# Four graph-attention layers over 4096 nodes with source lists and dense fallback

A Trainium2 kernel in Tile, and a series of changes to it. Each change is traced through the code, then its result is given.

The kernel runs four graph-attention layers over 4096 nodes, with targets in 32 tiles of 128 and blocks of 512. Early blocks of a layer are swept densely over all source tiles, while later tiles visit the first four source tiles and then only listed sources, whose feature rows `nc.gpsimd.indirect_dma_start` fetches from a DRAM table through index columns in `index[T]`. Each listed tile has `SHARED[T]` columns for all its targets and `QUADS[T]` sets of four columns, one per group of 32 targets, with mask bytes kept in `mlist`. `run` drives a software pipeline of fetch, begin, weigh and multiply with leads `LEAD = (0, 2, 3, 6)`, and between steps resumes generators for row projection and list building. Tile derives the waits from traced accesses, and a flag for overfull lists or an empty row starts `dense_layers`.

## The inputs

The reference program's inputs, by name, type and shape:

~~~text
x: float32 [4096, 256]
adj: int32 [4096, 4096]
L0_gnn_W: float32 [256, 256]
L0_gnn_b_W: float32 [256]
L0_gnn_a_vec: float32 [512]
L0_gnn_b_a: float32 [1]
L1_gnn_W: float32 [256, 256]
L1_gnn_a: float32 [512, 1]
L2_gnn_W: float32 [4, 256, 64]
L2_gnn_a: float32 [4, 128]
L3_gnn_W: float32 [256, 256]
L3_gnn_a: float32 [512, 1]
L3_gnn_wtrans: float32 [512, 256]
~~~

## The kernel

This version passes the check below. Parts that the changes do not touch are left out, as marked.

~~~python
from contextlib import ExitStack
import concourse.bass as bass
import concourse.tile as tile
from concourse import mybir
from concourse.masks import make_identity
from concourse._compat import with_exitstack
F32 = mybir.dt.float32
F16 = mybir.dt.float16
BF16 = mybir.dt.bfloat16
U8 = mybir.dt.uint8
I32 = mybir.dt.int32
AF = mybir.ActivationFunctionType
ALU = mybir.AluOpType
AX = mybir.AxisListType
PSUM = bass.MemoryType.PSUM
P = 128
N = 4096
D = 256
NT = N // P
IB = 512
NIB = N // IB
IT = IB // P
CH = 4
NCH = NT // CH
SLOPE = 0.2
EPS = 1e-5
HEADS, DH = 4, 64
@with_exitstack
def dense_layers(ctx: ExitStack, tc: tile.TileContext, a: dict, out: bass.AP):
    nc = tc.nc
    const = ctx.enter_context(tc.tile_pool(name="const", bufs=1))
    gpool = ctx.enter_context(tc.tile_pool(name="g", bufs=1))
    wpool = ctx.enter_context(tc.tile_pool(name="w", bufs=2))
    prep = ctx.enter_context(tc.tile_pool(name="prep", bufs=1))
    mpool = ctx.enter_context(tc.tile_pool(name="mask", bufs=10))
    work = ctx.enter_context(tc.tile_pool(name="work", bufs=6))
    rows = ctx.enter_context(tc.tile_pool(name="rows", bufs=2))
    small = ctx.enter_context(tc.tile_pool(name="small", bufs=2))
    dram = ctx.enter_context(tc.tile_pool(name="dram", bufs=1, space=bass.MemoryType.DRAM))
    ps_acc = ctx.enter_context(tc.tile_pool(name="ps_acc", bufs=5, space=PSUM))
    ps_tp = ctx.enter_context(tc.tile_pool(name="ps_tp", bufs=1, space=PSUM))
    ps_mm = ctx.enter_context(tc.tile_pool(name="ps_mm", bufs=2, space=PSUM))
    ident = const.tile([P, P], F32, name="ident")
    make_identity(nc, ident)
    ones = const.tile([P, P], F32, name="ones")
    nc.gpsimd.memset(ones, 1.0)
    neghalf = const.tile([P, IT], F32, name="neghalf")
    nc.gpsimd.memset(neghalf, -0.5)
    mask_d = [dram.tile([P, NT, IB], U8, name=f"mask_d{ib}", tag=f"mask_d{ib}") for ib in range(NIB)]
    x_d = [
        [dram.tile([IB, D], F32, name=f"x{l}_d{ib}", tag=f"x{l}_d{ib}") for ib in range(NIB)]
        for l in range(3)
    ]
    def block_rows(ap):
        return ap.rearrange("(c p) d -> p c d", p=P)
    def x_rows(l, ib):
        if l == 0:
            return block_rows(a["x"][ib * IB : (ib + 1) * IB, :])
        return block_rows(x_d[l - 1][ib])
    def load_mask(l, ib, c, stage):
        m = mpool.tile([P, CH, IB], U8, name=f"m_{l}_{ib}_{c}", tag="m")
# ... lines 62 to 64 left out
        raw = stage.tile([P, CH, IB], I32, name=f"raw_{ib}_{c}", tag="raw")
# ... lines 66 to 76 left out
    def weights(l):
        L = Layer()
# ... lines 79 to 81 left out
        L.w = wpool.tile([P, 2, ncols], F32, name=f"w{l}", tag="w")
        L.bias = None
        if l == 2:
# ... lines 85 to 89 left out
            wt = prep.tile([DH, HEADS, D], F32, name="wt2", tag="wt")
            nc.sync.dma_start(wt, a["L2_WT"].rearrange("h o i -> o h i"))
            av = prep.tile([DH, HEADS, 2], F32, name="av2", tag="av")
            nc.sync.dma_start(av, a["L2_av"])
            ps = ps_mm.tile([P, 2, 2 * HEADS], F32, name="wa2", tag="mm")
# ... lines 95 to 117 left out
        wt = prep.tile([P, 2, D], F32, name=f"wt{l}", tag="wt")
        nc.sync.dma_start(wt, a[srcT].rearrange("(c p) i -> p c i", p=P))
        av = prep.tile([P, 2, 2], F32, name=f"av{l}", tag="av")
        nc.sync.dma_start(av, a[f"L{l}_av"])
        ps = ps_mm.tile([P, 2, 2], F32, name=f"wa{l}", tag="mm")
# ... lines 123 to 139 left out
        if l == 0:
            L.bias = prep.tile([1, D + 2], F32, name="bias0", tag="bias")
            nc.sync.dma_start(L.bias[:, 0:D], a["L0_bW_row"])
            ba = prep.tile([1, 1], F32, name="ba0", tag="ba")
            nc.sync.dma_start(ba, a["L0_ba"])
            bc = prep.tile([P, 2], F32, name="bc0", tag="bc")
            nc.sync.dma_start(bc, a["L0_bW_col"])
            pb = ps_mm.tile([1, 2], F32, name="pb0", tag="mm")
# ... lines 148 to 154 left out
    def node_tiles(L, gc_pool):
        l, H = L.l, L.heads
        tags = (("ga",), ("gb",), ("ga",), ("gb", "gc"))[l]
        L.g = []
        for tag in tags:
            g = (gc_pool if tag == "gc" else gpool).tile(
                [P, NT, D + 1 if tag == "gc" else D + HEADS], F32, name=f"g{l}_{tag}", tag=tag
            )
            L.g.append(g)
        L.st = small.tile([P, NT, 2 * H], F32, name=f"st{l}", tag="st")
        L.c = small.tile([P, NT, H], F32, name=f"c{l}", tag="c")
        L.hs = small.tile([P, 2, NT], F32, name=f"hs{l}", tag="hs")
    def project(L, ib, xb):
        l, H = L.l, L.heads
        mv = small.tile([P, IT, 2], F32, name=f"mv_{l}_{ib}", tag="mv")
        for it in range(IT):
            st6 = small.tile([P, 6], F32, name=f"st6_{l}_{ib}_{it}", tag="st6")
            nc.vector.bn_stats(st6, xb[:, it, :])
            nc.vector.bn_aggr(mv[:, it, :], st6)
        rstd = small.tile([P, IT], F32, name=f"rstd_{l}_{ib}", tag="rstd")
        nc.vector.tensor_scalar(rstd, mv[:, :, 1], EPS, None, op0=ALU.add)
        nc.gpsimd.tensor_tensor(rstd, rstd, neghalf, op=ALU.pow)
        for it in range(IT):
            jt = ib * IT + it
            z = rows.tile([P, D], F32, name=f"z_{l}_{jt}", tag="z")
# ... lines 180 to 183 left out
            tp = ps_tp.tile([P, 2, P], F32, name=f"hTp_{l}_{jt}", tag="tp")
            for c in range(2):
                nc.tensor.transpose(tp[:, c, :], z[:, c * P : (c + 1) * P], ident)
            hT = rows.tile([P, 2, P], F32, name=f"hT_{l}_{jt}", tag="hT")
# ... lines 188 to 191 left out
            for k in range(2 if l == 3 else 1):
                n = D if k else D + 2 * H
                ps = ps_mm.tile([P, n], F32, name=f"pj_{l}_{jt}_{k}", tag="mm")
# ... lines 195 to 220 left out
    def column_sums(L):
        L.sums = []
        hs = small.tile([P, 2, 1], F32, name=f"hsum_{L.l}", tag="hsum", bufs=1)
        nc.vector.tensor_reduce(hs, L.hs, AX.X, ALU.add)
        for k in range(len(L.g)):
            ps = ps_mm.tile([P, D], F32, name=f"cs_{L.l}_{k}", tag="mm")
# ... lines 227 to 234 left out
            s = small.tile([P, D + 1], F32, name=f"sum_{L.l}_{k}", tag=f"sum{k}", bufs=1)
            nc.scalar.copy(s[:, 0:D], ps)
            nc.gpsimd.memset(s[:, D : D + 1], float(N))
            if L.bias is not None:
                pb = ps_mm.tile([P, D], F32, name=f"csb_{L.l}", tag="mm")
# ... lines 240 to 244 left out
    def target_rows(L, ib):
        grow = rows.tile([P, L.heads, IB], F32, name=f"grow_{L.l}_{ib}", tag="grow")
        for h in range(L.heads):
            ps = ps_mm.tile([P, IT, P], F32, name=f"sT_{L.l}_{ib}_{h}", tag="mm")
# ... lines 249 to 257 left out
    def weight(L, jt, h, grow, m):
        p = work.tile([P, IB], F32, name=f"p_{L.l}_{h}_{jt}", tag="p")
        op = ALU.min if L.l == 3 and h == 1 else ALU.max
        nc.vector.scalar_tensor_tensor(
            p, grow[:, h, :], L.c[:, jt, h : h + 1], m[:, jt % CH, :], op0=op, op1=ALU.mult
        )
        return p
    def attend(L, ib, h, grow, masks):
        accs = [
            ps_acc.tile([P, D + 1], F32, name=f"acc_{L.l}_{ib}_{h}_{it}", tag="acc")
# ... lines 268 to 280 left out
    def attend_heads(L, ib, grow, masks):
        accs = [
            ps_acc.tile([P, IB], F32, name=f"acc_{L.l}_{ib}_{k}", tag="acc") for k in range(3)
# ... lines 284 to 303 left out
    def elu_add(dst, y, x, name):
        n = rows.tile([P, D], F32, name=f"n_{name}", tag="elu_n", bufs=1)
        nc.vector.tensor_scalar(n, y, 0.0, None, op0=ALU.min)
        e = rows.tile([P, D], F32, name=f"ee_{name}", tag="elu_e", bufs=1)
        nc.scalar.activation(e, n, AF.Exp)
        nc.vector.tensor_sub(y, y, n)
        nc.vector.tensor_add(y, y, x)
        nc.vector.scalar_tensor_tensor(dst, e, -1.0, y, op0=ALU.add, op1=ALU.add)
    def heads_end(L, ib, accs, xb, xn):
        o = rows.tile([P, 3, IB], F32, name=f"o_{ib}", tag="o", bufs=1)
        for k in range(3):
            nc.scalar.copy(o[:, k, :], accs[k])
        for it in range(IT):
            tp = ps_tp.tile([P, 3, P], F32, name=f"oT_{ib}_{it}", tag="tp")
            for k in range(3):
                nc.tensor.transpose(tp[:, k, :], o[:, k, it * P : (it + 1) * P], ident)
            rz = small.tile([P, HEADS], F32, name=f"rz_{ib}_{it}", tag="rz4")
# ... lines 321 to 331 left out
    def attend_end(L, ib, h, accs, xb, xn):
        u = f"{L.l}_{ib}_{h}"
        for it in range(IT):
            acc = accs[it]
            y = rows.tile([P, D + 1], F32, name=f"y_{u}_{it}", tag="y")
            empty = small.tile([P, 1], F32, name=f"empty_{u}_{it}", tag="empty")
            nc.vector.tensor_scalar(empty, acc[:, D : D + 1], 0.0, None, op0=ALU.is_equal)
            nc.vector.scalar_tensor_tensor(y, L.sums[h], empty, acc, op0=ALU.mult, op1=ALU.add)
            rz = small.tile([P, 1], F32, name=f"rz_{u}_{it}", tag="rz")
# ... lines 341 to 354 left out
    def run_layer(L, nxt, stage):
# ... lines 356 to 358 left out
        for ib in range(NIB):
            xb = rows.tile([P, IT, D], F32, name=f"xb_{l}_{ib}", tag="xb")
            nc.sync.dma_start(xb, x_rows(l, ib))
            xn = rows.tile([P, IT, D], F32, name=f"xn_{l}_{ib}", tag="xn", bufs=1)
# ... lines 363 to 366 left out
            else:
                for h in range(L.heads):
                    attend_end(L, ib, h, attend(L, ib, h, grow, masks), xb, xn)
            dst = out[ib * IB : (ib + 1) * IB, :] if l == 3 else x_d[l][ib]
            nc.gpsimd.dma_start(block_rows(dst), xn)
            if nxt is not None:
                project(nxt, ib, xn)
    def next_layer(l, gc_pool=None):
        L = weights(l)
        node_tiles(L, gc_pool)
        return L
    L0 = next_layer(0)
    for ib in range(NIB):
        xb = rows.tile([P, IT, D], F32, name=f"xb_in_{ib}", tag="xb")
        nc.sync.dma_start(xb, x_rows(0, ib))
        project(L0, ib, xb)
    with tc.tile_pool(name="stage", bufs=2) as stage:
# ... lines 384 to 387 left out
    with tc.tile_pool(name="gc", bufs=1) as gc_pool:
# ... lines 389 to 391 left out
DP = CH
JT = NT - DP
TS0 = IT
DENSE = (4, 2, 1, 1)
ORDER = (None, (0, 4, 1, 5, 2, 6, 3, 7), (0, 4, 5, 6, 7, 2, 1, 3), (0, 2, 3, 4, 5, 6, 7, 1))
LISTED0 = 48
GR = 4
GP = P // GR
QUADS = (0,) * IT + (2,) * IT + (1,) * (NT - 2 * IT)
SHARED = (0,) * IT + (4, 3, 2, 2, 5, 5, 4, 4, 4, 4, 4, 3, 3, 3, 3, 3, 2, 3, 2, 2, 2, 2, 2, 2, 2, 2, 2, 1)
CAPS = tuple(GR * q + s for q, s in zip(QUADS, SHARED))
MAXCAP = max(CAPS)
OFFS = [sum(QUADS[:T]) + sum(SHARED[:T]) for T in range(NT + 1)]
NLIST = OFFS[NT]
BASE = 1 << 14
HALF = N // 2
LH = (1, 1, HEADS, 2)
PART = (D + 2, D + 2, DH + 2, D + 2)
GW = tuple(h * p for h, p in zip(LH, PART))
MW = IB // 4
MASKS_IN = {1: (2, False), 2: (1, False), 3: (1, True)}
FRONT = tuple(MW * ((l, False) in MASKS_IN.values()) for l in range(4))
TW = tuple(FRONT[l] + GW[l] + MW * ((l, True) in MASKS_IN.values()) for l in range(4))
LEAD = (0, 2, 3, 6)
@with_exitstack
def list_layers(ctx: ExitStack, tc: tile.TileContext, a: dict, out: bass.AP, flag):
    nc = tc.nc
    const = ctx.enter_context(tc.tile_pool(name="s_const", bufs=1))
    keep = ctx.enter_context(tc.tile_pool(name="s_keep", bufs=1))
    work = ctx.enter_context(tc.tile_pool(name="s_work", bufs=7))
    rows = ctx.enter_context(tc.tile_pool(name="s_rows", bufs=2))
    small = ctx.enter_context(tc.tile_pool(name="s_small", bufs=4))
    dram = ctx.enter_context(tc.tile_pool(name="s_dram", bufs=1, space=bass.MemoryType.DRAM))
    ps_acc = ctx.enter_context(tc.tile_pool(name="s_acc", bufs=6, space=PSUM))
    ps_mm = ctx.enter_context(tc.tile_pool(name="s_mm", bufs=2, space=PSUM))
    ident = const.tile([P, P], F32, name="s_ident")
    make_identity(nc, ident)
    ones = const.tile([P, P], F32, name="s_ones")
    nc.gpsimd.memset(ones, 1.0)
    eps = const.tile([P, 1], F32, name="s_eps")
    nc.gpsimd.memset(eps, EPS)
    minus = const.tile([P, 1], F32, name="s_minus")
    nc.gpsimd.memset(minus, -1.0)
    nc.scalar.preload_act_table_set("natural_log_exp_and_others")
    onesb = const.tile([P, P], F16, name="s_onesb")
    nc.gpsimd.memset(onesb, 1.0)
    tri = const.tile([P, P], F16, name="s_tri")
    nc.gpsimd.affine_select(
        tri, onesb, pattern=[[1, P]], compare_op=ALU.is_gt, fill=0.0, base=0, channel_multiplier=-1
    )
    nc.gpsimd.affine_select(
        tri, tri, pattern=[[1, P]], compare_op=ALU.not_equal, fill=-float(BASE), base=0, channel_multiplier=-1
    )
    places = const.tile([P, NT - TS0], F32, name="places")
    for T in range(TS0, NT):
        nc.gpsimd.memset(places[:, T - TS0 : T - TS0 + 1], float(2 * BASE + P * SHARED[T]))
    x = keep.tile([P, NT, D], F32, name="x")
    mpre = keep.tile([P, DP, N], U8, name="mpre")
    mlist = keep.tile([P, NLIST, P], U8, name="mlist")
    den0 = keep.tile([P, NT], F32, name="den0")
    over = keep.tile([P, NT - TS0], F32, name="over")
    table = [dram.tile([N + 1, TW[l]], F32, name=f"table{l}", tag=f"table{l}") for l in range(4)]
    mask_t = {
        b: dram.tile([N + 1, IB], U8, name=f"mask_t{b}", tag=f"mask_t{b}")
        for b in range(NIB)
        if b not in MASKS_IN
    }
    def table_rows(t, jt):
        r0 = jt // CH * CH * P
        r0 += 1 if r0 >= HALF else 0
        return t[r0 : r0 + CH * P, :].rearrange("(p k) d -> p k d", k=CH)
    def feature_rows(l, jt):
        return table_rows(table[l], jt)[:, :, FRONT[l] : FRONT[l] + GW[l]]
    def mask_rows(b, jt):
        if b not in MASKS_IN:
            return table_rows(mask_t[b], jt)
        l, behind = MASKS_IN[b]
        c0 = FRONT[l] + GW[l] if behind else 0
        return table_rows(table[l], jt)[:, :, c0 : c0 + MW].bitcast(U8)
    class Layer:
        pass
    layers = {}
    def weights(l, pool, prep, q):
        L = layers[l] = Layer()
# ... lines 476 to 478 left out
        L.w = pool.tile([P, 2, ncols], F32, name=f"s_w{l}", tag=f"s_w{l}")
        L.s = small.tile([P, NT, L.H], F32, name=f"s_s{l}", tag=f"s_s{l % 2}", bufs=1)
        L.ready = [False] * NT
        L.bias = None
        L.table = table[l]
        L.made = False
        L.making = make_weights(L, pool, prep, q)
        return L
    def make_weights(L, pool, prep, q):
        l = L.l
        if l == 2:
# ... lines 490 to 494 left out
            wt = prep.tile([DH, HEADS, D], F32, name="s_wt2", tag="wt")
            q.dma_start(wt, a["L2_WT"].rearrange("h o i -> o h i"))
            av = prep.tile([DH, HEADS, 2], F32, name="s_av2", tag="av")
            q.dma_start(av, a["L2_av"])
            yield 15.0
            ps = ps_mm.tile([P, 2, 2 * HEADS], F32, name="s_wa2", tag="mm")
# ... lines 501 to 529 left out
        wt = prep.tile([P, 2, D], F32, name=f"s_wt{l}", tag="wt")
        q.dma_start(wt, a[srcT].rearrange("(c p) i -> p c i", p=P))
        av = prep.tile([P, 2, 2], F32, name=f"s_av{l}", tag="av")
        q.dma_start(av, a[f"L{l}_av"])
        if l == 0:
            L.bias = prep.tile([1, D + 2], F32, name="s_bias0", tag="s_bias")
            q.dma_start(L.bias[:, 0:D], a["L0_bW_row"])
            ba = prep.tile([1, 1], F32, name="s_ba0", tag="ba")
            q.dma_start(ba, a["L0_ba"])
            bc = prep.tile([P, 2], F32, name="s_bc0", tag="bc")
            q.dma_start(bc, a["L0_bW_col"])
        yield 15.0
        ps = ps_mm.tile([P, 2, 2], F32, name=f"s_wa{l}", tag="mm")
# ... lines 543 to 558 left out
        if l == 0:
            pb = ps_mm.tile([1, 2], F32, name="s_pb0", tag="mm")
# ... lines 561 to 566 left out
            pb = ps_mm.tile([P, D + 2], F32, name="s_pbb", tag="mm")
            nc.tensor.matmul(pb, lhsT=ones[0:1, :], rhs=L.bias, start=True, stop=True)
            L.bias = const.tile([P, D + 3], F32, name="s_bias_all")
# ... lines 570 to 575 left out
    clock = [0.0]
    def push(queue, work, delay=0.0):
        queue.append([work, clock[0] + delay])
    def pump(queue, n, width=1, force=False):
        k = 0
        while n and k < min(width, len(queue)):
            if queue[k][1] > clock[0] and not force:
                k += 1
                continue
            n -= 1
            try:
                queue[k][1] = clock[0] + (next(queue[k][0]) or 0.0)
            except StopIteration:
                queue.pop(k)
    def ensure(done):
        while not done():
            assert posts
            pump(posts, 1, force=True)
    stored = [-1] * NT
    def node_rows(L, T0):
# ... lines 596 to 599 left out
        mv = small.tile([P, 2, 2], F32, name=f"s_mv_{u}", tag="mv")
        for k, T in enumerate(tiles):
            st6 = small.tile([P, 6], F32, name=f"s_st6_{u}_{k}", tag="st6")
# ... lines 603 to 605 left out
        r = small.tile([P, 3, 2], F32, name=f"s_r_{u}", tag="r")
# ... lines 607 to 609 left out
        for k, T in enumerate(tiles):
            z = rows.tile([P, D], F32, name=f"s_z_{u}_{k}", tag="z", bufs=4)
# ... lines 612 to 621 left out
        for k, T in enumerate(tiles):
            tp = ps_mm.tile([P, 2, P], F32, name=f"s_tp_{u}_{k}", tag="mm")
            for c in range(2):
                nc.tensor.transpose(tp[:, c, :], zs[k][:, c * P : (c + 1) * P], ident)
            hT = rows.tile([P, 2, P], F32, name=f"s_hT_{u}_{k}", tag="hT")
# ... lines 627 to 638 left out
    def rows_of(L, pool):
        def f(T):
            if T < DP:
                return L.pre[:, T, :]
            return pool.tile([P, GW[L.l]], F32, name=f"s_g_{L.l}_{T}", tag="gout", bufs=3)
        return f
    def project(L, T, g, hT, r):
        l, H, n = L.l, L.H, L.part
        u = f"{l}_{T}"
        re = small.tile([P, H], F32, name=f"s_re_{u}", tag=f"re{H}")
        parts = g.rearrange("p (h n) -> p h n", h=H)
        for k in range(2 if l == 3 else 1):
            cols = D if k else D + 3 * H
            ps = ps_mm.tile([P, cols], F32, name=f"s_pj_{u}_{k}", tag="mm")
# ... lines 653 to 690 left out
    def list_constants(pool):
        place = pool.tile([P, P, JT // 2], F16, name="place")
# ... lines 693 to 696 left out
        lists = pool.tile([P, GR * top + max(SHARED), JT * IT], F16, name="lists")
# ... lines 698 to 703 left out
        code = pool.tile([P, IT, JT], F16, name="code")
# ... lines 705 to 714 left out
        pure = pool.tile([P, IT * GR, JT + 1], F16, name="pure")
# ... lines 716 to 722 left out
        shared = pool.tile([P, IT, JT + 1], F16, name="shared")
        nc.gpsimd.memset(shared[:, :, 0:1], float(2 * P))
        going = pool.tile([P, IT * GR, JT + 1], F16, name="going")
# ... lines 726 to 728 left out
    def list_sources(ib, seen, pool, consts):
# ... lines 730 to 736 left out
        def places_of(mine, width, name):
            pre = ps_mm.tile([P, width, JT], F32, name=f"pre_{name}_{ib}", tag="mm")
            nc.tensor.matmul(pre, lhsT=tri, rhs=mine[:, :, 1:], start=True, stop=True)
            tot = ps_mm.tile([P, width * (JT + 1)], F32, name=f"tot_{name}_{ib}", tag="mm")
            nc.tensor.matmul(tot, lhsT=onesb, rhs=mine.rearrange("p a j -> p (a j)"), start=True, stop=True)
            yield 0.5
            off = pool.tile([P, width, JT + 1], F32, name=f"off_{name}_{ib}", tag=f"off_{name}")
# ... lines 744 to 754 left out
        used = pool.tile([P, IT * GR, JT], F16, name=f"used_{ib}", tag="used")
        nc.vector.tensor_scalar(used, seen, 0.0, None, op0=ALU.is_gt)
        yield
        count = pool.tile([P, IT, JT], F32, name=f"count_{ib}", tag="count")
        nc.vector.tensor_reduce(count, used.rearrange("p (t g) j -> p t j g", g=GR), AX.X, ALU.add)
        one = pool.tile([P, IT, JT], F16, name=f"one_{ib}", tag="one")
# ... lines 761 to 771 left out
        place_p = pool.tile([P, IT, JT], F32, name=f"place_p_{ib}", tag="place_p")
        nc.vector.tensor_reduce(place_p, pos.rearrange("p (t g) j -> p t j g", g=GR), AX.X, ALU.min)
        whole = pool.tile([P, IT, JT], I32, name=f"whole_{ib}", tag="whole")
# ... lines 775 to 777 left out
        outside = pool.tile([P, IT, JT], F32, name=f"outside_{ib}", tag="outside")
# ... lines 779 to 788 left out
        posi = pool.tile([P, IT, JT], I32, name=f"posi_{ib}", tag="posi")
        nc.vector.tensor_tensor(posi, pos, place_p, op=ALU.min)
        yield
        low = pool.tile([P, 2, IT, JT], I32, name=f"low_{ib}", tag="low")
        nc.vector.tensor_scalar(low[:, 0], posi, P - 1, None, op0=ALU.bitwise_and)
        nc.vector.tensor_scalar(low[:, 1], posi, 7, None, op0=ALU.logical_shift_right)
        lof = pool.tile([P, IT, JT], F16, name=f"lof_{ib}", tag="lof")
        nc.vector.tensor_copy(lof, low[:, 0])
        hib = pool.tile([P, n], F16, name=f"hib_{ib}", tag="hib")
        nc.vector.tensor_copy(hib, low[:, 1].rearrange("p t j -> p (t j)"))
        yield
        val = pool.tile([P, MAXCAP, n], F16, name=f"val_{ib}", tag="val")
# ... lines 801 to 811 left out
        def one_hot(T, j):
            first = pool.tile([P, P, half], F16, name=f"first_{T}_{j}", tag="first", bufs=2)
            nc.vector.tensor_tensor(
                first,
                place,
                lof[:, T % IT, j : j + half].unsqueeze(1).to_broadcast([P, P, half]),
                op=ALU.is_equal,
            )
            return first
# ... lines 821 to 823 left out
        for t in range(IT):
            T = ib * IT + t
            cap = CAPS[T]
            ps = None
            for j in range(JT):
                if j % half == 0:
                    first = firsts.pop()
                    ahead.pop(0)
                    if ahead:
                        firsts.append(one_hot(*ahead[0]))
                    yield
                if ps is None:
                    ps = ps_mm.tile([P, MAXCAP], F32, name=f"idx_ps_{T}", tag="mm")
# ... lines 837 to 845 left out
            idx = keep.tile([P, cap], I32, name=f"idx_{T}", tag=f"idx_{T}")
            nc.vector.tensor_scalar(idx, ps[:, 0:cap], float(HALF), None, op0=ALU.add)
            index[T] = idx
            yield
    index = {}
    copies, quad_masks = {}, {}
    def list_order(T):
        q = QUADS[T]
        return [GR * q + k for k in range(SHARED[T])] + list(range(GR * q))
    def mask_slot(T, k):
        q = QUADS[T]
        if k >= GR * q:
            return OFFS[T] + k - GR * q, 0, P
        return OFFS[T] + SHARED[T] + k // GR, k % GR * GP, (k % GR + 1) * GP
    masks_of = [(T, k) for T in range(DENSE[0] * IT, NT) for k in list_order(T)]
    def gather_masks(n, tile=None):
        for T, k in list(masks_of):
            if not n or tile is None and T not in index:
                break
            if tile in (None, T):
                slot, c0, c1 = mask_slot(T, k)
                nc.gpsimd.indirect_dma_start(
                    out=mlist[:, slot, c0:c1],
                    out_offset=None,
                    in_=mask_t[T // IT],
                    in_offset=bass.IndirectOffsetOnAxis(ap=index[T][:, k : k + 1], axis=0),
                    element_offset=T % IT * P + c0,
                )
                masks_of.remove((T, k))
                n -= 1
    def find_flag():
        bad = small.tile([P, 4], F32, name="bad", tag="bad", bufs=1)
        nc.vector.tensor_reduce(bad[:, 0:1], over, AX.X, ALU.max)
        nc.vector.tensor_reduce(bad[:, 1:2], den0, AX.X, ALU.min)
        nc.vector.tensor_scalar(bad[:, 2:4], bad[:, 0:2], 0.0, None, op0=ALU.is_gt)
        nc.vector.tensor_scalar(bad[:, 3:4], bad[:, 3:4], -1.0, 1.0, op0=ALU.mult, op1=ALU.add)
        nc.vector.tensor_add(bad[:, 2:3], bad[:, 2:3], bad[:, 3:4])
        yield
        ps = ps_mm.tile([1, 1], F32, name="bad_ps", tag="mm")
        nc.tensor.matmul(ps, lhsT=bad[:, 2:3], rhs=ones[:, 0:1], start=True, stop=True)
        yield
        nc.vector.tensor_scalar(flag, ps, 0.0, None, op0=ALU.is_gt)
    def target_rows(L, T0, nt, big, nact):
        w = nt * P
        grow = (L.big if big else L.pool).tile(
# ... lines 891 to 893 left out
        for h0 in range(0, L.H, per):
            hs = range(h0, min(L.H, h0 + per))
            ps = ps_mm.tile([P, len(hs), nt, P], F32, name=f"s_sT_{L.l}_{T0}_{h0}", tag="mm")
# ... lines 897 to 911 left out
    class Unit:
        def __init__(u, L, T0, nt, n, get, big=None, heads=None, like=None, cost=1.7, nact=0, rates=(2, 0, 0), per=1, quads=0):
            u.L, u.T0, u.nt, u.n, u.get, u.big = L, T0, nt, n, get, big
            u.heads = list(range(L.H) if heads is None else heads)
            u.like, u.cost, u.nact, u.rates = like, cost, nact, rates
            u.per, u.quads = per, quads
            u.on_end = None
            u.grow = u.accs = None
            u.steps = {}
        def plan(u):
            return [(u, i) for i in range(u.n)]
        def is_ready(u):
            return all(u.L.ready[u.T0 : u.T0 + u.nt])
        def prepare(u):
            if u.grow is None and u.like:
                u.like.prepare()
                u.grow = u.like.grow
            if u.grow is None:
                ensure(u.is_ready)
                u.grow = target_rows(u.L, u.T0, u.nt, u.big, u.nact)
        def fetch(u, i):
            u.prepare()
            u.steps[i] = u.get(i)
        def begin(u, i):
            if (u.L.l, u.T0, i) in quad_masks:
                nc.scalar.copy(*quad_masks.pop((u.L.l, u.T0, i)))
            if u.nact and i < u.n - u.quads:
                heads, g, m = u.steps[i]
                w = work.tile([P, u.L.H, P], F32, name=f"s_p_{u.L.l}_{u.T0}_{i}", tag="p")
                n = u.L.part
                for h in range(u.L.H - u.nact, u.L.H):
                    nc.scalar.activation(
                        w[:, h, :], u.grow[:, h, :], AF.Relu, scale=g[h][:, n - 1 : n], bias=minus
                    )
                u.steps[i] += (w,)
        def weigh_quad(u, i):
            L, H, n = u.L, u.L.H, u.L.part
            heads, g, m = u.steps[i]
            p = work.tile([P, H, P], F32, name=f"s_p_{L.l}_{u.T0}_{i}", tag="p")
# ... lines 951 to 987 left out
        def weigh(u, i):
# ... lines 989 to 995 left out
            else:
                p = work.tile([P, len(heads), w], F32, name=f"s_p_{L.l}_{u.T0}_{i}_{heads[0]}", tag="p")
# ... lines 998 to 1017 left out
        def multiply(u, i):
# ... lines 1019 to 1029 left out
            else:
                if first:
                    u.accs = [
                        {
                            h: ps_acc.tile([P, n], F32, name=f"s_acc_{L.l}_{u.T0 + it}_{h}", tag="acc")
# ... lines 1035 to 1050 left out
        def multiply_rows(u, g, p, first, last):
            if first:
                u.accs = [ps_acc.tile([P, HEADS, DH + 1], F32, name=f"s_acch_{u.T0}", tag="acc")]
# ... lines 1054 to 1063 left out
        def multiply_heads(u, heads, g, p, first, last):
            if first:
                if heads[0] == 0:
                    u.accs = []
                u.accs.append(
                    ps_acc.tile([DH + 1, u.nt * P], F32, name=f"s_accm_2_{u.T0}_{heads[0]}", tag="acc")
# ... lines 1070 to 1079 left out
        def end(u):
            l = u.L.l
            for it in range(u.nt):
                T = u.T0 + it
# ... lines 1084 to 1092 left out
    def end0(T, acc):
        acc = acc[0]
        nc.vector.tensor_copy(den0[:, T : T + 1], acc[:, D : D + 1])
        rz = small.tile([P, 1], F32, name=f"s_rz_0_{T}", tag="rz")
        nc.vector.reciprocal(rz, den0[:, T : T + 1])
        nc.vector.scalar_tensor_tensor(
            x[:, T, :], acc[:, 0:D], rz, x[:, T, :], op0=ALU.mult, op1=ALU.add
        )
        stored[T] = 0
    def elu_add(dst, y, scale, T, u):
        e = layers[1].big.tile([P, D], F32, name=f"s_e_{u}", tag="elu_e", bufs=2)
        r = layers[1].big.tile([P, D], F32, name=f"s_er_{u}", tag="elu_r", bufs=2)
        nc.scalar.activation(e, y, AF.Exp, scale=scale)
        nc.scalar.activation(r, y, AF.Relu, scale=scale)
        yield 1.5
        nc.vector.scalar_tensor_tensor(r, e, 1.0, r, op0=ALU.min, op1=ALU.add)
        nc.vector.scalar_tensor_tensor(dst, r, -1.0, x[:, T, :], op0=ALU.add, op1=ALU.add)
    def end1(T, acc):
        acc = acc[0]
        rz = small.tile([P, 1], F32, name=f"s_rz_1_{T}", tag="rz")
        nc.vector.reciprocal(rz, acc[:, D : D + 1])
        yield from elu_add(x[:, T, :], acc[:, 0:D], rz, T, f"1_{T}")
        stored[T] = 1
    def end2(u, it, T):
# ... lines 1117 to 1119 left out
        else:
            o = big.tile([DH + 1, HEADS, P], F32, name=f"s_o_{T}", tag="o", bufs=2)
# ... lines 1122 to 1124 left out
            tp = ps_mm.tile([P, HEADS, DH + 1], F32, name=f"s_oT_{T}", tag="mm")
# ... lines 1126 to 1130 left out
        rz = small.tile([P, HEADS], F32, name=f"s_rz_2_{T}", tag="rz4")
        nc.vector.reciprocal(rz, tp[:, :, DH])
        y = big.tile([P, HEADS, DH], F32, name=f"s_y2_{T}", tag="y2", bufs=2)
# ... lines 1134 to 1139 left out
    def end3(T, acc):
        big = layers[3].big
        rz = small.tile([P, 2], F32, name=f"s_rz_3_{T}_{len(acc)}", tag="rz2")
        if 0 in acc:
            y = firsts[T] = big.tile(
# ... lines 1145 to 1148 left out
        if 1 in acc:
            y = firsts.pop(T)
            nc.vector.reciprocal(rz[:, 1:2], acc[1][:, D : D + 1])
            nc.vector.scalar_tensor_tensor(
                y, acc[1][:, 0:D], rz[:, 1:2], y, op0=ALU.mult, op1=ALU.subtract
            )
            o = big.tile([P, D], F32, name=f"s_out_{T}", tag="out", bufs=3)
            yield from elu_add(o, y, -1.0, T, f"3_{T}")
            nc.sync.dma_start(out[T * P : (T + 1) * P, :], o)
    def run(plan):
        n = len(plan)
        for p in range(n + LEAD[3]):
            if p + 4 < n and plan[p + 4][1] == 0 and plan[p + 4][0].is_ready():
                plan[p + 4][0].prepare()
            for lead, stage in zip(LEAD, (Unit.fetch, Unit.begin, Unit.weigh, Unit.multiply)):
                if 0 <= p - lead < n:
                    stage(*plan[p - lead])
            if p >= LEAD[3]:
                u = plan[p - LEAD[3]][0]
                clock[0] += u.cost
                pump(posts, u.rates[0], width=2)
                pump(lists_q, u.rates[1])
                gather_masks(u.rates[2])
    def listed_sources(L, T, pool):
        heads = list(range(L.H))
        l, n = L.l, L.part
        at, behind = MASKS_IN.get(T // IT, (0, False))
        own = at == l > 0
        more = 0 if not own else (T % IT + 1 if behind else IT - T % IT) * MW // IT
        front = 0 if behind else more
        width = GW[l] + more
        c0 = width * 4 - P if behind else 0
        def gather(dst, k):
            nc.gpsimd.indirect_dma_start(
                out=dst,
                out_offset=None,
                in_=L.table,
                in_offset=bass.IndirectOffsetOnAxis(ap=index[T][:, k : k + 1], axis=0),
                element_offset=FRONT[l] - front,
            )
        def get(i):
            if i < DP:
                g = L.g[:, i, :] if l == 0 else L.pre[:, i, :]
                m = mpre[:, i, T * P : (T + 1) * P]
                return heads, [g[:, h * n : (h + 1) * n] for h in heads], m
            ensure(lambda: all(L.ready))
            while T not in index:
                pump(lists_q, 1, force=True)
            if at == 0:
                gather_masks(CAPS[T], T)
            k = i - DP
            m = mlist[:, OFFS[T] + k, :]
            if k < SHARED[T]:
                wide = pool.tile([P, width], F32, name=f"s_gg_{l}_{T}_{k}", tag="gg")
                gather(wide, GR * QUADS[T] + k)
                if own:
                    kept, m = m, wide.bitcast(U8)[:, c0 : c0 + P]
                    copies[l, T, i] = kept, m
                g = wide[:, front : front + GW[l]]
                return heads, [g[:, h * n : (h + 1) * n] for h in heads], m
            q = k - SHARED[T]
            wide = pool.tile([P, GR, width], F32, name=f"s_gq_{l}_{T}_{q}", tag="gq", bufs=2)
            for a in range(GR):
                gather(wide[:, a, :], q * GR + a)
            if own:
                first = wide.bitcast(U8)[:, :, c0 : c0 + GP]
                rows_at, groups_at, bytes_at = (list(d) for d in first.ap)
                groups_at[0] += GP
                quad_masks[l, T, i] = m.rearrange("p (a i) -> p a i", a=GR), bass.AP(first.tensor, first.offset, [rows_at, groups_at, bytes_at])
            return heads, wide[:, :, front : front + GW[l]], m
        return get
    with ExitStack() as phase:
        prep = phase.enter_context(tc.tile_pool(name="s_prep", bufs=1))
        lists_p = phase.enter_context(tc.tile_pool(name="s_lists", bufs=1))
        stage = phase.enter_context(tc.tile_pool(name="s_stage", bufs=4))
        mpool = phase.enter_context(tc.tile_pool(name="s_mask", bufs=5))
        gpool = phase.enter_context(tc.tile_pool(name="s_g0", bufs=1))
        big0 = phase.enter_context(tc.tile_pool(name="s_big0", bufs=2))
        gat0 = phase.enter_context(tc.tile_pool(name="s_gather0", bufs=4))
        def load_x(b):
            nc.sync.dma_start(
                x[:, b * IT : (b + 1) * IT, :],
                a["x"][b * IB : (b + 1) * IB, :].rearrange("(c p) d -> p c d", p=P),
            )
            for T in (b * IT, b * IT + 2):
                push(posts, node_rows(L0, T))
        def zero_rows():
            zero = prep.tile([1, 2 * D], F32, name="zero", tag="wt")
            nc.gpsimd.memset(zero, 0.0)
            for b in mask_t:
                nc.sync.dma_start(mask_t[b][HALF : HALF + 1, :], zero[:, 0 : IB // 4].bitcast(U8))
            for l in range(4):
                for k in range(0, TW[l], D + 2):
                    n = min(D + 2, TW[l] - k)
                    nc.sync.dma_start(table[l][HALF : HALF + 1, k : k + n], zero[:, 0:n])
        L0 = weights(0, prep, prep, nc.scalar)
        next(L0.making)
        L0.g = gpool.tile([P, NT, GW[0]], F32, name="g0")
# ... lines 1247 to 1252 left out
        for s in range(dense_steps):
            if s % CH == 0:
                order.append((s // NT, s % NT // CH))
            order += [(DENSE[0] + k // NCH, k % NCH) for k, at in enumerate(sides) if at == s]
        loaded = {}
        seen = {}
        def load():
            n = len(loaded)
            if n == len(order):
                return
            ib, c = order[n]
            loaded[order[n]] = []
            for h in range(2):
                raw = stage.tile([P, half, IB], I32, name=f"s_raw_{ib}_{c}_{h}", tag="raw")
                r0 = (c * CH + h * half) * P
                nc.sync.dma_start(
                    raw,
                    a["adjT"][r0 : r0 + half * P, ib * IB : (ib + 1) * IB].rearrange(
                        "(c p) i -> p c i", p=P
                    ),
                )
                loaded[ib, c].append(raw)
        def mask_chunk(ib, c):
            load()
            if ib == 0:
                behind(c)
            m = (
                mpre[:, :, ib * IB : (ib + 1) * IB]
                if c == 0
                else mpool.tile([P, CH, IB], U8, name=f"s_m_{ib}_{c}", tag="m")
            )
            for h, raw in enumerate(loaded[ib, c]):
                nc.vector.tensor_scalar(m[:, h * half : (h + 1) * half, :], raw, 0.0, None, op0=ALU.is_gt)
            if c > 0 or ib in MASKS_IN:
                nc.sync.dma_start(mask_rows(ib, c * CH), m)
            if ib > 0:
                if c == 0:
                    seen[ib] = lists_p.tile([P, IT * GR, JT], BF16, name=f"seen_{ib}", tag="seen", bufs=4)
                else:
                    nc.vector.tensor_reduce(
                        seen[ib][:, :, (c - 1) * CH : c * CH].rearrange("p a j -> p j a"),
                        m.rearrange("p j i -> p (j i)")
                        .bitcast(I32)
# ... lines 1296 to 1299 left out
                if c == NCH - 1:
                    push(lists_q, list_sources(ib, seen[ib], lists_p, consts))
            return m
        def behind(c):
            if c + 4 < NIB:
                load_x(c + 4)
            if c == 4:
                zero_rows()
            if c == 5:
                L1 = weights(1, const, prep, nc.sync)
                L1.pre = keep.tile([P, DP, GW[1]], F32, name="pre1")
                L1.rows = rows_of(L1, rows)
                L1.pool = rows
                next(L1.making)
                push(posts, L1.making, 15.0)
        def block(ib):
            masks = {}
            def get(jt):
                if jt % CH == 0:
                    masks[jt // CH] = mask_chunk(ib, jt // CH)
                for k, at in enumerate(sides):
                    if at == ib * NT + jt:
                        mask_chunk(DENSE[0] + k // NCH, k % NCH)
                ensure(lambda: L0.ready[jt])
                return [0], [L0.g[:, jt, :]], masks[jt // CH][:, jt % CH, :]
            return Unit(L0, ib * IT, IT, NT, get, big="growb", rates=(2, 2, 1))
        load_x(0)
        load()
        for b in range(1, 4):
            load_x(b)
        consts = list_constants(lists_p)
        for _ in L0.making:
            pass
        plan, listed = [], []
        for T in range(DENSE[0] * IT, NT):
            u = Unit(
                L0,
                T,
                1,
                DP + SHARED[T] + QUADS[T],
                listed_sources(L0, T, gat0),
                cost=0.45,
                rates=(1, 2, 0),
                quads=QUADS[T],
            )
            listed += u.plan()
# ... lines 1346 to 1352 left out
        run(plan + listed)
        push(lists_q, find_flag())
        while lists_q:
            pump(lists_q, 1, force=True)
            pump(posts, 1, force=True)
    late = ctx.enter_context(tc.tile_pool(name="s_late", bufs=1))
    gat = ctx.enter_context(tc.tile_pool(name="s_gather", bufs=6))
    stream = ctx.enter_context(tc.tile_pool(name="s_stream", bufs=3))
    for l in (2, 3):
        L = weights(l, late, late, nc.sync)
        L.pre = late.tile([P, DP, GW[l]], F32, name=f"pre{l}")
        L.rows = rows_of(L, late)
        L.pool = late
    def late_weights():
        for l in (2, 3):
            yield from layers[l].making
# ... lines 1369 to 1372 left out
    for l in (1, 2, 3):
        L = layers[l]
        def all_sources(L, T0, nt, heads, per):
# ... lines 1376 to 1379 left out
            def get(i):
                jt, k = divmod(i, per)
                jt = ORDER[L.l][jt // CH] * CH + jt % CH
                mine = heads[k : k + 1] if per > 1 else heads
                if jt < DP:
                    ensure(lambda: L.ready[jt])
                    return mine, [L.pre[:, jt, h * n : (h + 1) * n] for h in mine], mpre[:, jt, w]
                if jt % CH == 0 and k == 0:
                    ensure(lambda: all(L.ready[jt : jt + CH]))
                    gt = stream.tile(
                        [P, CH, n * len(heads)], F32, name=f"s_gs_{L.l}_{T0}_{jt}_{heads[0]}", tag="gs"
                    )
                    nc.sync.dma_start(gt, feature_rows(L.l, jt)[:, :, cols])
                    mt = stream.tile([P, CH, nt * P], U8, name=f"s_ms_{L.l}_{T0}_{jt}_{heads[0]}", tag="ms")
                    nc.sync.dma_start(mt, mask_rows(T0 // IT, jt)[:, :, 0 : nt * P])
                    held["t"] = gt, mt
                gt, mt = held["t"]
                h0 = heads[0]
                return (
                    mine,
                    [gt[:, jt % CH, (h - h0) * n : (h - h0 + 1) * n] for h in mine],
                    mt[:, jt % CH, :],
                )
# ... lines 1403 to 1446 left out
def gat_layers(tc: tile.TileContext, a: dict, out: bass.AP):
    nc = tc.nc
    with tc.tile_pool(name="flag", bufs=1) as pool:
        flag = pool.tile([1, 1], I32, name="flag")
        with tc.manual_schedule(engines={mybir.EngineType.Pool}):
            list_layers(tc, a, out, flag)
        again = nc.values_load(flag[0:1, 0:1], min_val=0, max_val=1)
        with tc.If(again > 0):
            dense_layers(tc, a, out)
def kernel(**inputs):
# ... lines 1457 to 1460 left out
    def a_columns(x):
        return x.reshape(2, 2, P).transpose(2, 1, 0)
# ... lines 1463 to 1483 left out
    for name, x in laid.items():
        x = np.ascontiguousarray(x)
        arrays[f"in_{name}"] = x
        args[name] = nc.dram_tensor(
            f"in_{name}", x.shape, mybir.dt.from_np(x.dtype), kind="ExternalInput"
        ).ap()
    out = nc.dram_tensor("out_0", (N, D), F32, kind="ExternalOutput").ap()
# ... lines 1491 to 1494 left out
~~~

## The check

Each version is built for the chip and then run in the instruction-level simulator with its race detector on. The run must end, and the outputs must be finite and agree with the reference within bounds. A version can fail by a data race (a PSUM bank conflict among them), a semaphore race, a deadlock, NaN or inf, wrong values, a read of memory that it has not written, or a refusal by the build. The simulator fills memory that was never written with NaN and refuses most reads of bytes that still belong to an earlier tile. Tile gives a tile its slot at its first write; tiles of one tag take their slots in the order in which the code first writes them, while other ready work may be reordered; a deadlock over slots is found when the kernel is built.

## Change 1, to the kernel above

This one passes the check and is taken as given; a later change starts from it.

~~~diff
--- before.py
+++ after.py
@@ -413,6 +413,8 @@
 FRONT = tuple(MW * ((l, False) in MASKS_IN.values()) for l in range(4))
 TW = tuple(FRONT[l] + GW[l] + MW * ((l, True) in MASKS_IN.values()) for l in range(4))
 LEAD = (0, 2, 3, 6)
+RUN = 2
+TURNS = (4, 5, 6, 1, 7, 2, 3)
 @with_exitstack
 def list_layers(ctx: ExitStack, tc: tile.TileContext, a: dict, out: bass.AP, flag):
     nc = tc.nc
@@ -445,6 +447,19 @@
     places = const.tile([P, NT - TS0], F32, name="places")
     for T in range(TS0, NT):
         nc.gpsimd.memset(places[:, T - TS0 : T - TS0 + 1], float(2 * BASE + P * SHARED[T]))
+    pause = const.tile([P, 256], F32, name="pause")
+    gathers = [0]
+    def gather(dst, src, index_ap, offset):
+        nc.gpsimd.indirect_dma_start(
+            out=dst,
+            out_offset=None,
+            in_=src,
+            in_offset=bass.IndirectOffsetOnAxis(ap=index_ap, axis=0),
+            element_offset=offset,
+        )
+        gathers[0] += 1
+        if gathers[0] % RUN == 0:
+            nc.gpsimd.memset(pause, 0.0)
     x = keep.tile([P, NT, D], F32, name="x")
     mpre = keep.tile([P, DP, N], U8, name="mpre")
     mlist = keep.tile([P, NLIST, P], U8, name="mlist")
@@ -1178,14 +1193,8 @@
         front = 0 if behind else more
         width = GW[l] + more
         c0 = width * 4 - P if behind else 0
-        def gather(dst, k):
-            nc.gpsimd.indirect_dma_start(
-                out=dst,
-                out_offset=None,
-                in_=L.table,
-                in_offset=bass.IndirectOffsetOnAxis(ap=index[T][:, k : k + 1], axis=0),
-                element_offset=FRONT[l] - front,
-            )
+        def gather_rows(dst, k):
+            gather(dst, L.table, index[T][:, k : k + 1], FRONT[l] - front)
         def get(i):
             if i < DP:
                 g = L.g[:, i, :] if l == 0 else L.pre[:, i, :]
@@ -1200,7 +1209,7 @@
             m = mlist[:, OFFS[T] + k, :]
             if k < SHARED[T]:
                 wide = pool.tile([P, width], F32, name=f"s_gg_{l}_{T}_{k}", tag="gg")
-                gather(wide, GR * QUADS[T] + k)
+                gather_rows(wide, GR * QUADS[T] + k)
                 if own:
                     kept, m = m, wide.bitcast(U8)[:, c0 : c0 + P]
                     copies[l, T, i] = kept, m
@@ -1209,7 +1218,7 @@
             q = k - SHARED[T]
             wide = pool.tile([P, GR, width], F32, name=f"s_gq_{l}_{T}_{q}", tag="gq", bufs=2)
             for a in range(GR):
-                gather(wide[:, a, :], q * GR + a)
+                gather_rows(wide[:, a, :], q * GR + a)
             if own:
                 first = wide.bitcast(U8)[:, :, c0 : c0 + GP]
                 rows_at, groups_at, bytes_at = (list(d) for d in first.ap)
@@ -1256,6 +1265,7 @@
             order += [(DENSE[0] + k // NCH, k % NCH) for k, at in enumerate(sides) if at == s]
         loaded = {}
         seen = {}
+        waiting, turns = {}, list(TURNS)
         def load():
             n = len(loaded)
             if n == len(order):
@@ -1298,7 +1308,9 @@
                         ALU.max,
                     )
                 if c == NCH - 1:
-                    push(lists_q, list_sources(ib, seen[ib], lists_p, consts))
+                    waiting[ib] = list_sources(ib, seen[ib], lists_p, consts)
+                    while turns and turns[0] in waiting:
+                        push(lists_q, waiting.pop(turns.pop(0)))
             return m
         def behind(c):
             if c + 4 < NIB:
~~~

## Change 2, on top of change 1

~~~diff
--- before.py
+++ after.py
@@ -879,13 +879,7 @@
                 break
             if tile in (None, T):
                 slot, c0, c1 = mask_slot(T, k)
-                nc.gpsimd.indirect_dma_start(
-                    out=mlist[:, slot, c0:c1],
-                    out_offset=None,
-                    in_=mask_t[T // IT],
-                    in_offset=bass.IndirectOffsetOnAxis(ap=index[T][:, k : k + 1], axis=0),
-                    element_offset=T % IT * P + c0,
-                )
+                gather(mlist[:, slot, c0:c1], mask_t[T // IT], index[T][:, k : k + 1], T % IT * P + c0)
                 masks_of.remove((T, k))
                 n -= 1
     def find_flag():
~~~

The change makes `gather_masks` issue its mask gathers through the shared `gather` helper, so that they also count towards the memsets of `pause`. Two things are to be checked: whether `gather` receives the same destination, source, index column and element offset as the replaced call, and whether the added memsets of `pause` on the Pool queue depend on nothing issued after them.

`gather` passes `dst` to `out`, `src` to `in_`, `index_ap` to `IndirectOffsetOnAxis` with `axis=0`, and `offset` to `element_offset`; `out_offset` is `None` in both forms. The new call supplies `mlist[:, slot, c0:c1]`, `mask_t[T // IT]`, `index[T][:, k : k + 1]` and `T % IT * P + c0`, the four expressions that the removed call held. `masks_of.remove((T, k))` and `n -= 1` still follow once per column, so the 100 columns of tiles 16 to 31 are issued in the same order with the same operands.

`pause` is one tile of a pool with `bufs=1`, already allocated, so no slot is added. With `RUN = 2`, 100 more counted gathers add 50 memsets. A memset reads no tensor and writes only `pause`, which no printed line reads; the only earlier access is another memset of zeros from the same engine. The Trainium skill (PSUM) calls the GpSimdE queue strict FIFO. Each added memset therefore depends only on work ahead of it, and delays the gathers behind it by one finite instruction.

Verdict: it passes the check.

Result: the version passed the check.

## Change 3, to the kernel above

~~~diff
--- before.py
+++ after.py
@@ -1172,8 +1172,8 @@
     def listed_sources(L, T, pool):
         heads = list(range(L.H))
         l, n = L.l, L.part
-        at, behind = MASKS_IN.get(T // IT, (0, False))
-        own = at == l > 0
+        at, behind = MASKS_IN.get(T // IT, (-1, False))
+        own = at == l
         more = 0 if not own else (T % IT + 1 if behind else IT - T % IT) * MW // IT
         front = 0 if behind else more
         width = GW[l] + more
~~~

The change makes `listed_sources` use -1 instead of 0 as the default of `at` for blocks outside `MASKS_IN`, and shortens the test for `own` to `at == l`. Two things are to be checked: whether `own` keeps its value for every layer and tile, and whether each tile's masks from `mask_t` are gathered into `mlist` before they are read, given the test `if at == 0`.

Blocks 1, 2 and 3 have `at` equal to 2, 1 and 1, so `at == l > 0` and `at == l` agree in every layer. Blocks 4 to 7 had `at` 0, for which the old test was false in all four layers; -1 equals no layer either. `own` keeps its value, and `more`, `front` and `width` with it.

The 0 had a second reader. In `get`, `if at == 0:` guards `gather_masks(CAPS[T], T)`, which issues every column of `T` still in `masks_of` before `m = mlist[:, OFFS[T] + k, :]`. For tiles 16 to 31 it is now never entered. The other printed call, `gather_masks(u.rates[2])`, issues at most one column per dense step under `rates=(2, 2, 1)`, none per listed step under `rates=(1, 2, 0)`, and stops at `break` while `index` lacks the leading tile. It has 100 columns to cover.

A tile whose index is finished by `while T not in index:`, just above the dead test, has had no column gathered. `get` returns its `mlist` slot regardless; Tile has no traced write to place before that read, and never-written bytes are read.

Verdict: it reads memory that it has not written, or goes out of bounds.

Result: the version read memory that it had not written, or went out of bounds.

~~~text
RuntimeError: Attempt to read data for sbuf tensor mlist_134 (id: 16) accessed memory that's partially uninitialized
~~~

## Change 4, on top of change 2

~~~diff
--- before.py
+++ after.py
@@ -1302,9 +1302,7 @@
                         ALU.max,
                     )
                 if c == NCH - 1:
-                    waiting[ib] = list_sources(ib, seen[ib], lists_p, consts)
-                    while turns and turns[0] in waiting:
-                        push(lists_q, waiting.pop(turns.pop(0)))
+                    push(lists_q, list_sources(ib, seen[ib], lists_p, consts))
             return m
         def behind(c):
             if c + 4 < NIB:
~~~

The change pushes each `list_sources` generator to `lists_q` as soon as its block's last mask chunk is made, leaving `waiting` and `turns` unused. Two things are to be checked: whether the four slots of `seen` are released in time for the blocks that follow in this order, and whether `index[T]` is complete for each tile when `gather_masks` and `get` need it.

`seen` tiles share four slots, and blocks 1 to 7 each take one at their `c == 1` reduction. `if c == NCH - 1:` follows a block's last reduction, so a generator enters `lists_q` with every write of its own `seen` already traced. `pump(lists_q, ...)` has width 1 and resumes only the head, whose reads therefore wait on no `seen` slot still to be given out. No complete block is held back for `TURNS` any more. The push is the very line of the kernel above, so writes and reads of `seen` stand in that kernel's code order; the memsets of `pause` touch nothing else.

`index[T] = idx` stands after the `tensor_scalar` that writes `idx`, in a tile with its own tag `idx_{T}`. `gather_masks` without a tile breaks while `T not in index`. `get` loops on `pump(lists_q, 1, force=True)`, and every generator ahead of its block's belongs to a complete block, so the forced resumes reach it. The closing `while lists_q:` drains the rest, so blocks 1 to 3 have their indices before the later layers.

Verdict: it passes the check.

Result: the version passed the check.
